# Re-weighting the round costs that interleave the chains with the scan, and per-site scratch for the norm aggregation

A Trainium2 kernel in raw Bass, reviewed for correctness before it was run.

## The reference

~~~python
import numpy as np
import jax
import jax.numpy as jnp
def _softmax(x, axis=-1):
    return jax.nn.softmax(x, axis=axis)
def _gelu(x):
    return jax.nn.gelu(x, approximate=True)
def _silu(x):
    return jax.nn.silu(x)
def _sigmoid(x):
    return jax.nn.sigmoid(x)
def _layernorm(x, axis=-1, eps=1e-05):
    m = jnp.mean(x, axis=axis, keepdims=True)
    v = jnp.var(x, axis=axis, keepdims=True)
    return (x - m) / jnp.sqrt(v + eps)
def _scatter_add(tgt, idx, src, axis=0):
    return tgt.at[idx].add(src)
def _segment_sum(src, seg, n):
    return jax.ops.segment_sum(src, seg, n)
kernel_name = 'mk_sandwich_d2_jaxref_r8_c7999a'
def setup_inputs(seed: int=0):
    np.random.seed(seed)
    _w = jnp.asarray
    def _L0_attn_setup():
        import jax, jax.numpy as jnp
        import numpy as np
        import math
        EMBED_DIM = 256
        HEAD_NUM = 2
        B, S = (2, 512)
        key = jax.random.key(seed)
        ks = jax.random.split(key, 9)
        bf16 = jnp.bfloat16
        d = EMBED_DIM
        scale = 1.0 / math.sqrt(d)
        base = jax.random.normal(ks[0], (B, S, d), dtype=bf16)
        def lin(k):
            kw, kb = jax.random.split(k)
            W = jax.random.uniform(kw, (d, d), dtype=jnp.float32, minval=-scale, maxval=scale).astype(bf16)
            b = jax.random.uniform(kb, (d,), dtype=jnp.float32, minval=-scale, maxval=scale).astype(bf16)
            return (W, b)
        Wq, bq = lin(ks[1])
        Wk, bk = lin(ks[2])
        Wv, bv = lin(ks[3])
        Wo, bo = lin(ks[4])
        return {'base': base, 'Wq': Wq, 'bq': bq, 'Wk': Wk, 'bk': bk, 'Wv': Wv, 'bv': bv, 'Wo': Wo, 'bo': bo}
    _L0_attn_in = _L0_attn_setup()
    def _L0_ffn_setup():
        import jax, jax.numpy as jnp
        import numpy as np
        B, S, DIM = (2, 256, 256)
        INTER = 176
        E = 8
        K = 2
        SHARED = 1
        ROUTE_SCALE = 1.0
        def _expert(xt, w1, w2, w3, cw=None):
            h = jax.nn.silu((xt @ w1.T).astype(jnp.float32)) * (xt @ w3.T).astype(jnp.float32)
            if cw is not None:
                h = cw[:, None] * h
            return h.astype(xt.dtype) @ w2.T
        key = jax.random.key(seed)
        ks = jax.random.split(key, 9)
        bf = lambda k, shape: (jax.random.normal(k, shape, dtype=jnp.float32) * 0.02).astype(jnp.bfloat16)
        return {'x': jax.random.normal(ks[0], (B, S, DIM), dtype=jnp.float32).astype(jnp.bfloat16), 'gate_w': jax.random.normal(ks[1], (E, DIM), dtype=jnp.float32) * 0.02, 'gate_b': jax.random.normal(ks[2], (E,), dtype=jnp.float32) * 0.01, 'w1': bf(ks[3], (E, INTER, DIM)), 'w2': bf(ks[4], (E, DIM, INTER)), 'w3': bf(ks[5], (E, INTER, DIM)), 'sw1': bf(ks[6], (SHARED * INTER, DIM)), 'sw2': bf(ks[7], (DIM, SHARED * INTER)), 'sw3': bf(ks[8], (SHARED * INTER, DIM))}
    _L0_ffn_in = _L0_ffn_setup()
    def _L1_attn_setup():
        import jax, jax.numpy as jnp
        import numpy as np
        D_MODEL = 256
        D_INNER = 512
        D_XB = 64
        D_STATE = 16
        D_CONV = 4
        DT_RANK = 128
        BATCH = 2
        SEQLEN = 128
        NXB = D_XB // D_STATE
        NC = D_INNER // D_STATE
        REP = NC // NXB
        DPG = D_INNER // NC
        def _mamba_fwd(hidden_states, W_in, W_dt, b_dt, conv_w, conv_b, A_log, D_param, W_out):
            b, l, _ = hidden_states.shape
            A = -jnp.exp(A_log)
            zxbcdt = hidden_states @ W_in.T
            splits = np.cumsum([D_INNER, D_XB, D_XB, D_INNER])
            z, x, Bm, Cm, dtl = jnp.split(zxbcdt, splits, axis=-1)
            dt_full = dtl @ W_dt.T + b_dt
            delta = jax.nn.softplus(dt_full + b_dt)
            x = x.transpose(0, 2, 1).reshape(b, NXB, D_STATE, l)
            x = jnp.repeat(x, REP, axis=1).reshape(b, D_INNER, l)
            x = jax.lax.conv_general_dilated(x, conv_w, (1,), [(D_CONV - 1, 0)], dimension_numbers=('NCH', 'OIH', 'NCH'), feature_group_count=D_INNER)
            x = jax.nn.silu(x + conv_b[None, :, None])
            Bg = jnp.repeat(Bm.reshape(b, l, NXB, D_STATE), REP, axis=2)
            Cg = Cm.reshape(b, l, NC, D_STATE)
            u_t = x.transpose(2, 0, 1)
            d_t = delta.transpose(1, 0, 2)
            B_t = Bg.transpose(1, 0, 2, 3)
            C_t = Cg.transpose(1, 0, 2, 3)
            A_g = A.reshape(NC, DPG, D_STATE)
            def step(state, inp):
                u, dlt, Bs, Cs = inp
                dA = jnp.exp(dlt.reshape(b, NC, DPG)[..., None] * A_g)
                du = (dlt * u).reshape(b, NC, DPG)
                state = dA * state + du[..., None] * Bs[:, :, None, :]
                y = jnp.einsum('bgdn,bgn->bgd', state, Cs).reshape(b, D_INNER)
                return (state, y)
            init = jnp.zeros((b, NC, DPG, D_STATE), jnp.float32)
            _, ys = jax.lax.scan(step, init, (u_t, d_t, B_t, C_t))
            y = ys.transpose(1, 0, 2)
            y = y + x.transpose(0, 2, 1) * D_param
            y = y * jax.nn.silu(z)
            return y @ W_out.T
        key = jax.random.key(seed)
        ks = jax.random.split(key, 8)
        s = 0.02
        hidden_states = jax.random.normal(ks[0], (BATCH, SEQLEN, D_MODEL), jnp.float32)
        W_in = jax.random.normal(ks[1], (2 * D_XB + 2 * D_INNER + DT_RANK, D_MODEL), jnp.float32) * s
        dt_std = DT_RANK ** (-0.5)
        W_dt = jax.random.uniform(ks[2], (D_INNER, DT_RANK), jnp.float32, -dt_std, dt_std)
        dt = jnp.exp(jax.random.uniform(ks[3], (D_INNER,), jnp.float32) * (np.log(0.1) - np.log(0.001)) + np.log(0.001))
        dt = jnp.clip(dt, 0.0001)
        b_dt = dt + jnp.log(-jnp.expm1(-dt))
        conv_w = jax.random.normal(ks[4], (D_INNER, 1, D_CONV), jnp.float32) * D_CONV ** (-0.5)
        conv_b = jnp.zeros((D_INNER,), jnp.float32)
        A_log = jnp.log(jnp.tile(jnp.arange(1, D_STATE + 1, dtype=jnp.float32), (D_INNER, 1)))
        D_param = jnp.ones((D_INNER,), jnp.float32)
        W_out = jax.random.normal(ks[5], (D_MODEL, D_INNER), jnp.float32) * s
        return dict(hidden_states=hidden_states, W_in=W_in, W_dt=W_dt, b_dt=b_dt, conv_w=conv_w, conv_b=conv_b, A_log=A_log, D_param=D_param, W_out=W_out)
    _L1_attn_in = _L1_attn_setup()
    def _L1_ffn_setup():
        import jax, jax.numpy as jnp
        import numpy as np
        DIM = 256
        HIDDEN = 1024
        GROUP = 64
        def _ternary_weight(w, group_size):
            wb = w.astype(jnp.bfloat16)
            wg = wb.reshape(-1, group_size)
            scale = jnp.clip(jnp.mean(jnp.abs(wg), axis=-1, keepdims=True), 1e-08, None)
            q = jnp.clip(jnp.round(wg / scale), -1.0, 1.0)
            qs = (q * scale).reshape(w.shape).astype(w.dtype)
            return w + jax.lax.stop_gradient(qs - w)
        def _rms_norm(x):
            eps = jnp.asarray(jnp.finfo(x.dtype).eps, x.dtype)
            ms = jnp.mean(jnp.square(x), axis=-1, keepdims=True)
            return x * jax.lax.rsqrt(ms + eps)
        key = jax.random.key(seed)
        k_x, k_fc, k_proj = jax.random.split(key, 3)
        x = jax.random.normal(k_x, (4, 512, DIM), dtype=jnp.float32)
        W_fc = jax.random.normal(k_fc, (HIDDEN, DIM), dtype=jnp.float32) / np.sqrt(DIM)
        W_proj = jax.random.normal(k_proj, (DIM, HIDDEN), dtype=jnp.float32) / np.sqrt(HIDDEN)
        return {'x': x, 'W_fc': W_fc, 'W_proj': W_proj}
    _L1_ffn_in = _L1_ffn_setup()
    _d = {'L0_attn_base': _L0_attn_in['base'], 'L0_attn_Wq': _L0_attn_in['Wq'], 'L0_attn_bq': _L0_attn_in['bq'], 'L0_attn_Wk': _L0_attn_in['Wk'], 'L0_attn_bk': _L0_attn_in['bk'], 'L0_attn_Wv': _L0_attn_in['Wv'], 'L0_attn_bv': _L0_attn_in['bv'], 'L0_attn_Wo': _L0_attn_in['Wo'], 'L0_attn_bo': _L0_attn_in['bo'], 'L0_ffn_gate_w': _L0_ffn_in['gate_w'], 'L0_ffn_gate_b': _L0_ffn_in['gate_b'], 'L0_ffn_w1': _L0_ffn_in['w1'], 'L0_ffn_w2': _L0_ffn_in['w2'], 'L0_ffn_w3': _L0_ffn_in['w3'], 'L0_ffn_sw1': _L0_ffn_in['sw1'], 'L0_ffn_sw2': _L0_ffn_in['sw2'], 'L0_ffn_sw3': _L0_ffn_in['sw3'], 'L1_attn_W_in': _L1_attn_in['W_in'], 'L1_attn_W_dt': _L1_attn_in['W_dt'], 'L1_attn_b_dt': _L1_attn_in['b_dt'], 'L1_attn_conv_w': _L1_attn_in['conv_w'], 'L1_attn_conv_b': _L1_attn_in['conv_b'], 'L1_attn_A_log': _L1_attn_in['A_log'], 'L1_attn_D_param': _L1_attn_in['D_param'], 'L1_attn_W_out': _L1_attn_in['W_out'], 'L1_ffn_W_fc': _L1_ffn_in['W_fc'], 'L1_ffn_W_proj': _L1_ffn_in['W_proj']}
    _x0 = _d['L0_attn_base']
    _d['L0_attn_base'] = jax.random.normal(jax.random.fold_in(jax.random.key(seed), 1), (8, 512, 256), dtype=_x0.dtype)
    del _x0
    return _d
def reference(L0_attn_base, L0_attn_Wq, L0_attn_bq, L0_attn_Wk, L0_attn_bk, L0_attn_Wv, L0_attn_bv, L0_attn_Wo, L0_attn_bo, L0_ffn_gate_w, L0_ffn_gate_b, L0_ffn_w1, L0_ffn_w2, L0_ffn_w3, L0_ffn_sw1, L0_ffn_sw2, L0_ffn_sw3, L1_attn_W_in, L1_attn_W_dt, L1_attn_b_dt, L1_attn_conv_w, L1_attn_conv_b, L1_attn_A_log, L1_attn_D_param, L1_attn_W_out, L1_ffn_W_fc, L1_ffn_W_proj):
    def _L0_attn_ref(base, Wq, bq, Wk, bk, Wv, bv, Wo, bo):
        import jax, jax.numpy as jnp
        import numpy as np
        import math
        EMBED_DIM = 256
        HEAD_NUM = 2
        B, S = (2, 512)
        H = HEAD_NUM
        b, s, d = base.shape
        hd = d // H
        relu = jax.nn.relu
        q = relu(base @ Wq.T + bq)
        k = relu(base @ Wk.T + bk)
        v = relu(base @ Wv.T + bv)
        def split_heads(x):
            return x.reshape(b, s, H, hd).transpose(0, 2, 1, 3)
        q, k, v = (split_heads(q), split_heads(k), split_heads(v))
        scale = 1.0 / math.sqrt(hd)
        scores = jnp.einsum('bhqd,bhkd->bhqk', q, k) * jnp.asarray(scale, q.dtype)
        attn = jax.nn.softmax(scores, axis=-1)
        y = jnp.einsum('bhqk,bhkd->bhqd', attn, v)
        y = y.transpose(0, 2, 1, 3).reshape(b, s, d)
        y = relu(y @ Wo.T + bo)
        return y.astype(base.dtype)
    def _L0_ffn_ref(x, gate_w, gate_b, w1, w2, w3, sw1, sw2, sw3):
        import jax, jax.numpy as jnp
        import numpy as np
        B, S, DIM = (2, 256, 256)
        INTER = 176
        E = 8
        K = 2
        SHARED = 1
        ROUTE_SCALE = 1.0
        def _expert(xt, w1, w2, w3, cw=None):
            h = jax.nn.silu((xt @ w1.T).astype(jnp.float32)) * (xt @ w3.T).astype(jnp.float32)
            if cw is not None:
                h = cw[:, None] * h
            return h.astype(xt.dtype) @ w2.T
        Bx, Sx, D = x.shape
        xt = x.reshape(-1, D)
        T = xt.shape[0]
        scores = xt.astype(jnp.float32) @ gate_w.T
        scores = jnp.sqrt(jax.nn.softplus(scores))
        biased = scores + gate_b
        _, idx = jax.lax.top_k(biased, K)
        weights = jnp.take_along_axis(scores, idx, axis=1) * ROUTE_SCALE
        cw = jnp.einsum('tk,tke->te', weights, jax.nn.one_hot(idx, E, dtype=jnp.float32))
        y = jnp.zeros((T, D), dtype=xt.dtype)
        for e in range(E):
            y = y + _expert(xt, w1[e], w2[e], w3[e], cw[:, e])
        z = _expert(xt, sw1, sw2, sw3)
        return (y + z).reshape(Bx, Sx, D)
    def _L1_attn_ref(hidden_states, W_in, W_dt, b_dt, conv_w, conv_b, A_log, D_param, W_out):
        import jax, jax.numpy as jnp
        import numpy as np
        D_MODEL = 256
        D_INNER = 512
        D_XB = 64
        D_STATE = 16
        D_CONV = 4
        DT_RANK = 128
        BATCH = 2
        SEQLEN = 128
        NXB = D_XB // D_STATE
        NC = D_INNER // D_STATE
        REP = NC // NXB
        DPG = D_INNER // NC
        def _mamba_fwd(hidden_states, W_in, W_dt, b_dt, conv_w, conv_b, A_log, D_param, W_out):
            b, l, _ = hidden_states.shape
            A = -jnp.exp(A_log)
            zxbcdt = hidden_states @ W_in.T
            splits = np.cumsum([D_INNER, D_XB, D_XB, D_INNER])
            z, x, Bm, Cm, dtl = jnp.split(zxbcdt, splits, axis=-1)
            dt_full = dtl @ W_dt.T + b_dt
            delta = jax.nn.softplus(dt_full + b_dt)
            x = x.transpose(0, 2, 1).reshape(b, NXB, D_STATE, l)
            x = jnp.repeat(x, REP, axis=1).reshape(b, D_INNER, l)
            x = jax.lax.conv_general_dilated(x, conv_w, (1,), [(D_CONV - 1, 0)], dimension_numbers=('NCH', 'OIH', 'NCH'), feature_group_count=D_INNER)
            x = jax.nn.silu(x + conv_b[None, :, None])
            Bg = jnp.repeat(Bm.reshape(b, l, NXB, D_STATE), REP, axis=2)
            Cg = Cm.reshape(b, l, NC, D_STATE)
            u_t = x.transpose(2, 0, 1)
            d_t = delta.transpose(1, 0, 2)
            B_t = Bg.transpose(1, 0, 2, 3)
            C_t = Cg.transpose(1, 0, 2, 3)
            A_g = A.reshape(NC, DPG, D_STATE)
            def step(state, inp):
                u, dlt, Bs, Cs = inp
                dA = jnp.exp(dlt.reshape(b, NC, DPG)[..., None] * A_g)
                du = (dlt * u).reshape(b, NC, DPG)
                state = dA * state + du[..., None] * Bs[:, :, None, :]
                y = jnp.einsum('bgdn,bgn->bgd', state, Cs).reshape(b, D_INNER)
                return (state, y)
            init = jnp.zeros((b, NC, DPG, D_STATE), jnp.float32)
            _, ys = jax.lax.scan(step, init, (u_t, d_t, B_t, C_t))
            y = ys.transpose(1, 0, 2)
            y = y + x.transpose(0, 2, 1) * D_param
            y = y * jax.nn.silu(z)
            return y @ W_out.T
        return _mamba_fwd(hidden_states, W_in, W_dt, b_dt, conv_w, conv_b, A_log, D_param, W_out)
    def _L1_ffn_ref(x, W_fc, W_proj):
        import jax, jax.numpy as jnp
        import numpy as np
        DIM = 256
        HIDDEN = 1024
        GROUP = 64
        def _ternary_weight(w, group_size):
            wb = w.astype(jnp.bfloat16)
            wg = wb.reshape(-1, group_size)
            scale = jnp.clip(jnp.mean(jnp.abs(wg), axis=-1, keepdims=True), 1e-08, None)
            q = jnp.clip(jnp.round(wg / scale), -1.0, 1.0)
            qs = (q * scale).reshape(w.shape).astype(w.dtype)
            return w + jax.lax.stop_gradient(qs - w)
        def _rms_norm(x):
            eps = jnp.asarray(jnp.finfo(x.dtype).eps, x.dtype)
            ms = jnp.mean(jnp.square(x), axis=-1, keepdims=True)
            return x * jax.lax.rsqrt(ms + eps)
        w1 = _ternary_weight(W_fc, GROUP)
        h = jnp.einsum('bsd,hd->bsh', x, w1)
        h = jnp.square(jax.nn.relu(h))
        hn = _rms_norm(h)
        w2 = _ternary_weight(W_proj, GROUP)
        return jnp.einsum('bsh,dh->bsd', hn, w2)
    x = L0_attn_base
    x = x + _layernorm(_L0_attn_ref(_layernorm(x, axis=-1), L0_attn_Wq, L0_attn_bq, L0_attn_Wk, L0_attn_bk, L0_attn_Wv, L0_attn_bv, L0_attn_Wo, L0_attn_bo), axis=-1)
    x = x + _layernorm(_L0_ffn_ref(_layernorm(x, axis=-1), L0_ffn_gate_w, L0_ffn_gate_b, L0_ffn_w1, L0_ffn_w2, L0_ffn_w3, L0_ffn_sw1, L0_ffn_sw2, L0_ffn_sw3), axis=-1)
    x = x + _layernorm(_L1_attn_ref(_layernorm(x, axis=-1), L1_attn_W_in, L1_attn_W_dt, L1_attn_b_dt, L1_attn_conv_w, L1_attn_conv_b, L1_attn_A_log, L1_attn_D_param, L1_attn_W_out), axis=-1)
    x = x + _layernorm(_L1_ffn_ref(_layernorm(x, axis=-1), L1_ffn_W_fc, L1_ffn_W_proj), axis=-1)
    return x
_drawn_inputs = setup_inputs
def setup_inputs(seed=0):
    import zlib
    import numpy as np
    out = dict(_drawn_inputs(seed))
    spreads = {'L1_attn_conv_b': (0.0, 0.1), 'L1_attn_D_param': (1.0, 0.2)}
    factors = {'L1_attn_W_dt': 8.0, 'L1_attn_b_dt': 7.433, 'L1_attn_A_log': 6.349}
    for name, (base, spread) in spreads.items():
        noise = np.random.default_rng([zlib.crc32(name.encode()), seed]).standard_normal(out[name].shape)
        drawn = base * np.exp(spread * noise) if base else spread * noise
        out[name] = jnp.asarray(drawn.astype(out[name].dtype))
    for name, factor in factors.items():
        out[name] = (out[name] * factor).astype(out[name].dtype)
    return out
~~~

## The kernel before

This version passed the check below.

Parts that the change does not touch are left out, as marked.

~~~python
from contextlib import ExitStack
import concourse.bass as bass
from concourse import mybir
F32 = mybir.dt.float32
BF16 = mybir.dt.bfloat16
ALU = mybir.AluOpType
ACT = mybir.ActivationFunctionType
AX = mybir.AxisListType
P = 128
NBATCH = 8
T = 512
NT = T // P
D = 256
KD = D // P
HEADS = 2
ATTN_SCALE = 0.08837890625
NEXP = 8
INTER = 176
ROUTED = NEXP * INTER
HID = ROUTED + INTER
MCH = (HID + P - 1) // P
RCH = ROUTED // P
LASTM = HID - (MCH - 1) * P
DIN = 512
CT = DIN // P
NST = 16
NXB = 4
Y_LAG = 5
TAPS = 4
FF = 1024
FM = FF // P
GROUP = 64
PER = 64
EPER = 2 * PER
LPER = 3 * PER
BPER = 4 * PER
LN_EPS = 1e-5
F32_EPS = 1.1920929e-07
ZC, XC, BC, CC, DC = 0, 512, 576, 640, 1152
WCOLS = 1280
XE, XB = 3, 4
C_BANK, CONV_BANK, D_BANK = (2, 1, 2, 0), (0, 2, 1, 0), (2, 1, 0, 2)
# ... lines 43 to 51 left out
def is_seq(s, n):
    return s.reg is None and s.n == n
def wait(eng, sem, value):
    if not (isinstance(value, int) and value <= 0):
        eng.wait_ge(sem, value)
def counted(eng, value):
# ... lines 58 to 74 left out
def pipelined(stages, items):
    placed = [(st[2] if len(st) > 2 else d, st[0], st[1]) for d, st in enumerate(stages)]
    depth = max(d for d, _, _ in placed)
    return [[(e, (name, i - d)) for d, e, name in reversed(placed) if 0 <= i - d < items]
            for i in range(items + depth)]
def placed_at(*steps):
    out = [[] for _ in range(1 + max(at for at, _, _ in steps))]
    for at, e, step in steps:
        out[at].append((e, step))
    return out
def early_rounds():
# ... lines 86 to 92 left out
    for i in range(4):
        b = begin[i]
        steps += [(b, "P", ("scores", 2 * i)), (b + 1, "A", ("raw", 2 * i)), (b + 2, "P", ("scores", 2 * i + 1)),
                  (b + 3, "A", ("raw", 2 * i + 1)), (b + 4, "V", ("scale", i)), (b + 5, "V", ("max", i)),
                  (b + 6, "V", ("shift", i)), (b + 7, "A", ("exp", i)), (b + 8, "V", ("sum", i)),
                  (b + 9, "V", ("recip", i)), (b + 10, "V", ("probs", i)),
                  (turn[i], "P", ("turn", i)), (turn[i] + 1, "A", ("turned", i))]
# ... lines 100 to 152 left out
            r[-2].append(("V", ("o", "stats0")))
    r += [[("V", "gram_pick"), ("V", ("o", "stats"))], [("V", "ms")], [("V", "rms_eps"), ("V", ("o", "aggr"))], [("G", "rms")],
          [("V", "o_r2")], [("V", "o_var")], [("V", ("o", "eps"))], [("G", ("o", "rstd"))], [("V", "o_scale")],
          [("V", ("o", "shift"))], [("A", ("o", "apply"))], [("G", ("o", "add"))], [("S", "store")]]
    return r
def gate_rounds():
    r = []
    for i in range(CT):
        r += [[("P", ("z", i))], [("A", ("z_tanh", i))], [("V", ("z_silu", i))]]
        if i > 0:
            r[-3].append(("V", ("gated_y", i - 1)))
    return r
def quant_rounds():
    r = []
    for w in range(2):
        r += [[(e, (n, w))] for e, n in (("S", "load"), ("V", "cast"), ("V", "abs"), ("V", "sum"), ("V", "mean"),
                                         ("V", "clip"), ("V", "above"), ("V", "below"), ("V", "plus"), ("V", "minus"),
                                         ("V", "sign"), ("V", "scale"))]
        for h in range(2):
            r += [[("P", ("turn", 2 * w + h))], [("A", ("turned", 2 * w + h))]]
    return r
EARLY, LATE, BACK, QUANT, GATE = early_rounds(), late_rounds(), back_rounds(), quant_rounds(), gate_rounds()
COST = {
    "x_turn": 8, "x_turned": 12, "qk": 10, "qk_out": 7, "v": 6, "v_out": 7, "scores": 5, "raw": 7, "scale": 5, "max": 13,
    "shift": 6, "exp": 15, "probs": 6, "turn": 8, "turned": 11, "pv": 10, "pv_out": 7, "wo": 6, "wo_out": 7,
    "y_turn": 8, "y_turned": 12, "gate": 20, "gate_root": 55, "gate_log": 14, "cw_turn": 6, "cw_turned": 7,
    "up1": 6, "up3": 6, "tanh": 7, "weigh": 4, "silu": 7, "weighted": 7, "gated": 7, "down": 12, "h_turn": 8,
    "h_turned": 12, "dt": 15, "bm": 15, "dt_out": 7, "b_turn": 6, "b_turned": 12, "c": 15, "c_out": 7, "xs": 15, "x4": 24,
    "conv": 10, "x_tanh": 8, "x_one": 7, "u": 8, "d": 10, "d_abs": 14, "d_exp": 7, "d_log": 14, "d_round": 5, "d_fix": 7,
    "d_sum": 7, "delta": 14, "du": 14, "stats": 17, "stats0": 9, "center": 10, "divide": 10, "rstd": 10, "root": 10,
    "apply": 20, "add": 24, "wout": 25, "w_out": 7, "f_turn": 8, "f_turned": 7, "fc": 20, "relu": 7, "square": 7,
    "proj": 40, "gram": 24, "p_out": 6, "gram_pick": 8, "ms": 7, "rms": 10, "z": 15, "z_tanh": 7, "z_silu": 7,
    "gated_y": 8, "store": 8, "load": 60,
}
HOP = 4
OWN = 3
def cost(rnd):
    def of(step):
        name = step if isinstance(step, str) else step[1] if isinstance(step[1], str) else step[0]
        return COST.get(name, OWN)
    return HOP + max([OWN] + [sum(of(step) for e, step in rnd if e == engine) for engine in "PAGV"])
def place_of(rounds, step):
    return next(k for k, rnd in enumerate(rounds) if any(st == step for _, st in rnd))
def places(rounds):
    at = {}
    for r in rounds:
        for e, step in r:
            at.setdefault(e, {})[step] = len(at.get(e, {})) + 1
    return at
EARLY_AT, LATE_AT, BACK_AT, QUANT_AT = places(EARLY), places(LATE), places(GATE + BACK), places(QUANT)
assert all(len(at) <= EPER for at in EARLY_AT.values()) and all(len(at) <= LPER for at in LATE_AT.values())
assert all(len(at) <= BPER for at in BACK_AT.values())
EARLY_BANK = {("qk", 0): "x_turned", ("qk", 1): ("qk_out", 0), ("qk", 2): ("qk_out", 1), ("qk", 3): ("qk_out", 2),
              ("v", 0): ("qk_out", 3), ("v", 1): ("v_out", 0), ("scores", 0): ("v_out", 1), ("scores", 1): ("raw", 0),
              ("scores", 2): ("raw", 1), ("scores", 3): ("raw", 2), ("turn", 0): ("raw", 3), ("scores", 4): ("turned", 0),
              ("scores", 5): ("raw", 4), ("turn", 1): ("raw", 5), ("pv", 0): ("turned", 1), ("scores", 6): ("pv_out", 0),
              ("scores", 7): ("raw", 6), ("turn", 2): ("raw", 7), ("turn", 3): ("turned", 2), ("pv", 1): ("turned", 3),
              ("wo", 0): ("pv_out", 1), ("wo", 1): ("wo_out", 0), "y_turn": ("wo_out", 1), "gate": "y_turned",
              "cw_turn": "gate_abs"}
def sandwich(nc, base, wqT, bq, wkT, b_k, wvT, bv, woT, bo, gateT, gate_b, w1T, w3T, w2T, winT, wdtT, b_dt,
             conv_w, conv_b, a_log, d_param, woutT, w_fc, w_proj, ident, tri, sel_e, sel_n, out):
    c_rows = nc.dram_tensor("c_rows", [2, CT, P, T], F32).ap()
    ctx = ExitStack()
    with ctx:
        def sb(name, shape, dt=F32):
            return ctx.enter_context(nc.sbuf_tensor(name, shape, dt))
        def sem(name):
            return ctx.enter_context(nc.semaphore(name))
        wq, wk, wv, wo = (sb(n, [P, KD, D], BF16) for n in ("wq", "wk", "wv", "wo"))
        bqk = sb("bqk", [P, 2, HEADS], BF16)
        bqk_f = sb("bqk_f", [P, 2, HEADS])
        bvo = sb("bvo", [P, 2, D], BF16)
        wg_f = sb("wg_f", [P, KD, NEXP])
        wg_r = sb("wg_r", [P, KD, NEXP])
        wg = sb("wg", [P, KD, 3, NEXP], BF16)
# ... lines 228 to 260 left out
        NC, NDA, NDB, NS, NP = 5, 4, 2, 3, 4
# ... lines 262 to 266 left out
        def view(arena, at, shape, dt=F32):
# ... lines 268 to 272 left out
            if dt != F32:
                v = v.bitcast(dt)
            if len(shape) == 1:
                return v
            names = "abcd"[:len(shape)]
            return v.rearrange(f"p ({' '.join(names)}) -> p {' '.join(names)}", **dict(zip(names[1:], shape[1:])))
        qT = view(arena_e, 0, [HEADS, T], BF16)
        yT = qT
# ... lines 281 to 286 left out
        yo = view(arena_e, 3072, [NT, D], BF16)
        ranks = x_in[:].rearrange("p t d -> p (t d)").bitcast(F32).rearrange(
            "p (a t i j) -> p a t i j", a=2, t=NT, i=NEXP)
        g_gt, g_eq = ranks[:, 0], ranks[:, 1]
        hm = view(arena_l, 0, [MCH, T], BF16)
        gs = view(arena_l, 3328, [2, T])
        dtl = view(arena_l, 0, [T])
        bp = view(arena_l, 512, [NT, 2, 2, 64], BF16)
        br = view(arena_l, 1024, [NT, 64])
        d_q = view(arena_l, 512, [2, T])
        cs = view(arena_l, 1536, [2, T])
        x4 = view(arena_l, 2560, [2, T])
        def d_t(i):
            return view(arena_l, 3584 + T * i if i < 2 else 2560 + T * (i - 2), [T])
        x3 = view(arena_b, 0, [NT, D])
        x3T = view(arena_b, 1024, [KD, T])
        po = view(arena_b, 1024, [NT, D + P])
        hf = view(arena_b, 2560, [FM, T])
        tn = view(arena_b, 2560, [NT, D])
        zs = view(arena_b, 4608, [CT, T])
        st_f = view(arena_b, 0, [2048])
        st_b = view(arena_b, 2048, [2048], BF16)
        st_a = view(arena_b, 3072, [2048], BF16)
        st_q = view(arena_b, 4096, [2048], BF16)
        win_f = c_all[:].rearrange("p a t -> p (a t)").rearrange("p (k n) -> p k n", k=KD)
        win_r = u[:].rearrange("p a b t -> p (a b t)")[:, 0:KD * WCOLS].rearrange("p (k n) -> p k n", k=KD)
        taps = delta[:, 0, :].rearrange("p (c s h r) -> p c s h r", c=CT, s=TAPS, h=2)
        mask = du[:, 0, 0:NST]
        sites = ["x", "a", "y", "m", "h", "w", "f", "o"]
        st6 = {s: sb(f"st_{s}", [P, NT, 6]) for s in sites}
        mv = {s: sb(f"mv_{s}", [P, NT, 2]) for s in sites}
        ve = {s: sb(f"ve_{s}", [P, NT]) for s in "mhwfo"}
        rs = {s: sb(f"rs_{s}", [P, NT]) for s in "mhwfo"}
        sh = {s: sb(f"sh_{s}", [P, NT]) for s in "mhwfo"}
        carrier = sb("carrier", [P, 1])
        mb, vb, sd, ri = ({s: sb(f"{n}_{s}", [P, NT], dt) for s in "xay"}
                          for n, dt in (("mb", BF16), ("vb", BF16), ("sd", BF16), ("ri", F32)))
        esb = sb("esb", [P, 4, 2], BF16)
        hf4 = sb("hf4", [P, NT])
        mx = sb("mx", [P, 4, 2])
        es = sb("es", [P, 4, 2])
        er = sb("er", [P, 4, 2])
        g_ab, g_rl, g_t, g_l, g_q, g_c, g_s, g_sp, g_sc, g_bi, g_rk, cw = (
            sb(f"g{i}", [P, NT, NEXP]) for i in range(12))
        cwr = sb("cwr", [P, NT, NEXP])
        cwp = sb("cwp", [P, NT, 3 * NEXP], BF16)
        rms_s, rms_e, rms_r, r2, o_v, o_s = (sb(f"rm{i}", [P, NT]) for i in range(6))
        qsum, qthr, qnth = (sb(f"q{i}", [P, 32]) for i in range(3))
        qms, qsc = (sb(f"qb{i}", [P, 32], BF16) for i in range(2))
        ps_b = ctx.enter_context(nc.psum_tensor("ps_b", [P, 2, T], F32))
        ps_y = ctx.enter_context(nc.psum_tensor("ps_y", [P, T], F32))
        ps_x = ctx.enter_context(nc.psum_tensor("ps_x", [P, 5, T], F32))
        def xb(i):
            return ps_x[:, i, :].bitcast(BF16)
        early = {e: sem(f"early_{n}_done") for e, n in zip("PAVG", ("pe", "act", "dve", "pool"))}
        late = {e: sem(f"late_{n}_done") for e, n in zip("PAVG", ("pe", "act", "dve", "pool"))}
        back = {e: sem(f"back_{n}_done") for e, n in zip("PAVG", ("pe", "act", "dve", "pool"))}
        x_loaded = sem("x_loaded")
        c_stored = [sem(f"c_stored{i}") for i in range(2)]
        out_stored = sem("out_stored")
        b_spread = sem("b_spread")
        driven = sem("driven")
        decayed = sem("decayed")
        scanned = sem("scanned")
        multiplied = sem("multiplied")
        reduced = sem("reduced")
        y_taken = sem("y_taken")
        c_spread = [sem(f"c_spread{i}") for i in range(8)]
        w_ident = sem("w_ident")
# ... lines 356 to 368 left out
        ready_conv = sem("ready_conv")
        quant = {e: sem(f"quant_{n}_done") for e, n in zip("PAVS", ("pe", "act", "dve", "dma"))}
        ATTN_N, GATE_N, MOE_N, SSM_N = 8, 5, 4, 5
        def ea(s, e, step):
# ... lines 373 to 379 left out
        def last_inc(at, e, step, ins, sems, per):
            n = len(at[e])
            ins.then_inc(sems[e], per - n + 1 if at[e][step] == n else 1)
        def e_done(e, step, ins):
# ... lines 384 to 425 left out
        def early_pe(eng, s, step):
# ... lines 427 to 435 left out
            elif name == "qk":
                if i == 0 and is_seq(s, 0):
                    eng.wait_ge(w_attn, 16 * ATTN_N)
                h, w = i // 2, (wq, wk)[i % 2]
# ... lines 440 to 485 left out
        def late_pe(eng, s, step):
            name, i = parts_of(step)
            if name == "up1" or name == "up3":
                c = (i + RCH) % MCH
                m = LASTM if c == MCH - 1 else P
                if i == 0 and name == "up1":
                    eng.wait_ge(early["A"], ea(s, "A", "y_turned"))
                    wait(eng, late["A"], s.count(LPER, 0))
# ... lines 494 to 552 left out
            elif name == "conv":
                if i == 0 and is_seq(s, 0):
                    eng.wait_ge(ready_conv, 1)
                eng.wait_ge(late["A"], la(s, "A", (("c_out", 3), ("c_out", 2), ("x4", 1), ("x4", 1))[i]))
# ... lines 557 to 562 left out
            elif name == "d":
                if i == 0 and is_seq(s, 0):
                    eng.wait_ge(w_ssm, 16 * SSM_N)
                if i < 3:
# ... lines 567 to 571 left out
        def back_pe(eng, s, step):
# ... lines 573 to 597 left out
            elif name == "fc":
                if i == 0 and is_seq(s, 0):
                    eng.wait_ge(quant["A"], 4)
                eng.wait_ge(back["A"], bk(s, "A", ("f_turned", 1) if i == 0 else ("relu", i - 1)))
# ... lines 602 to 614 left out
        def scan_pe(eng, s, j, part):
            n = j + 1
            if part == 1 and 0 <= n < PER:
                if n == 0:
                    eng.wait_ge(late["A"], la(s, "A", "b_turned"))
# ... lines 620 to 771 left out
                eng.wait_ge(back["P"], bk(s, "P", ("fc", i)))
                ins = act(hf[:, i, :], ps_x[:, XB, :], ACT.Relu)
            elif name == "square":
                eng.wait_ge(back["A"], bk(s, "A", ("relu", i)))
                ins = act(hf[:, i, :], hf[:, i, :], ACT.Square)
            elif name == "p_out":
                eng.wait_ge(back["P"], bk(s, "P", ("gram", i)))
                ins = nc.scalar.copy(po[:, i, :], ps_x[:, XB, 0:D + P])
            b_done("A", step, ins)
        def scan_act(eng, s, j, part):
            n = j + 1
            if part == 0 and 0 <= n < PER:
                ct, st = n // NST, n % NST
                if st == 0:
                    eng.wait_ge(late["G"], la(s, "G", ("delta", ct)))
                if n == 0 and is_seq(s, 0):
                    eng.wait_ge(ready_in, 1)
                wait(eng, scanned, s.count(PER, n - NDA + 1))
                nc.scalar.activation(decay[:, n % NDA, :], delta[:, slot(s, ct), :], ACT.Exp,
                                     scale=a_neg[:, ct, st:st + 1]).then_inc(decayed, 1)
        def early_dve(eng, s, step):
            name, i = parts_of(step)
            ts, tt, stt = nc.vector.tensor_scalar, nc.vector.tensor_tensor, nc.vector.scalar_tensor_tensor
            src = {"x": x_in, "a": yo, "y": x1[:, s.par]}
            def own(prev):
                eng.wait_ge(early["V"], ea(s, "V", prev))
            if i == "stats":
                if name == "x":
                    eng.wait_ge(x_loaded, s.count(PER, PER))
                else:
                    own("wo_relu" if name == "a" else ("a", "add"))
                ins = norm_stats(name, lambda t: src[name][:, t, :])
            elif i == "aggr":
                own((name, "stats"))
                nc.vector.memset(carrier[:], 0.0)
                ins = norm_aggr(name)
            elif i == "round":
                own((name, "aggr"))
                nc.vector.tensor_copy(mb[name][:], mv[name][:, :, 0])
                ins = nc.vector.tensor_copy(vb[name][:], mv[name][:, :, 1])
            elif i == "eps16":
                own((name, "round"))
                ins = ts(vb[name][:], vb[name][:], LN_EPS, None, ALU.add)
            elif i == "center":
                if name == "x":
                    wait(eng, early["P"], s.count(EPER, 0))
                for t in range(NT):
                    ins = ts(xe[:, t, :], src[name][:, t, :], mb[name][:, t:t + 1], None, ALU.subtract)
            elif i == "inverse":
                eng.wait_ge(early["G"], ea(s, "G", (name, "root")))
                ins = nc.vector.reciprocal(ri[name][:], sd[name][:])
            elif i == "divide":
                own((name, "inverse"))
                for t in range(NT):
                    ins = ts(xe[:, t, :], xe[:, t, :], ri[name][:, t:t + 1], None, ALU.mult)
            elif i == "add":
                own(("a", "divide"))
                ins = tt(x1[:, s.par], x_in[:], xe, ALU.add)
            elif name == "qk_bias":
                eng.wait_ge(early["A"], ea(s, "A", ("qk_out", 2 * i + 1)))
                for j, dst in enumerate((qT, kT)):
                    ins = ts(dst[:, i, :], dst[:, i, :], bqk_f[:, j, i:i + 1], 0.0, ALU.add, ALU.max)
            elif name in ("v_bias", "wo_bias"):
                eng.wait_ge(early["A"], ea(s, "A", ("v_out" if name == "v_bias" else "wo_out", 1)))
                dst, j = (vv, 0) if name == "v_bias" else (yo, 1)
                ins = tt(dst, dst, bvo[:, j:j + 1, :].broadcast_to([P, NT, D]), ALU.add)
            elif name in ("v_relu", "wo_relu"):
                own("v_bias" if name == "v_relu" else "wo_bias")
                dst = (vv if name == "v_relu" else yo).rearrange("p t d -> p (t d)")
                ins = ts(dst, dst, 0.0, None, ALU.max)
            elif name == "scale":
                eng.wait_ge(early["A"], ea(s, "A", ("raw", 2 * i + 1)))
                e = ee[:, i % 2].rearrange("p j k -> p (j k)")
                ins = ts(e, e, ATTN_SCALE, None, ALU.mult)
            elif name == "max":
                own(("scale", i))
                ins = nc.vector.tensor_reduce(mx[:, i, :], ee[:, i % 2], AX.X, ALU.max)
            elif name == "shift":
                own(("max", i))
                for j in range(2):
                    ins = ts(ee[:, i % 2, j, :], ee[:, i % 2, j, :], mx[:, i, j:j + 1], None, ALU.subtract)
            elif name == "sum":
                eng.wait_ge(early["A"], ea(s, "A", ("exp", i)))
                ins = nc.vector.tensor_copy(esb[:, i, :], es[:, i, :])
            elif name == "recip":
                own(("sum", i))
                ins = nc.vector.reciprocal(er[:, i, :], esb[:, i, :])
            elif name == "probs":
# ... lines 860 to 893 left out
                ins = nc.vector.tensor_reduce(g_rk[:], g_gt, AX.X, ALU.add)
            elif name == "gate_pick":
                own("gate_rank")
                ins = stt(cw[:], g_rk[:], 2.0, g_sc[:], ALU.is_lt, ALU.mult)
            elif name == "cw_hi":
                own("gate_pick")
                ins = nc.vector.tensor_copy(cwp[:, :, 0:NEXP], cw[:])
            elif name == "cw_rest":
                own("cw_hi")
                ins = tt(cwr[:], cw[:], cwp[:, :, 0:NEXP], ALU.subtract)
            elif name == "cw_mid":
                own("cw_rest")
                ins = nc.vector.tensor_copy(cwp[:, :, NEXP:2 * NEXP], cwr[:])
            elif name == "cw_lo":
                own("cw_mid")
                ins = tt(cwp[:, :, 2 * NEXP:3 * NEXP], cwr[:], cwp[:, :, NEXP:2 * NEXP], ALU.subtract)
            e_done("V", step, ins)
        def late_dve(eng, s, step):
            name, i = parts_of(step)
            ts, tt, stt = nc.vector.tensor_scalar, nc.vector.tensor_tensor, nc.vector.scalar_tensor_tensor
            src = {"m": lambda t: half_bank(t // 2, t), "h": lambda t: x2[:, s.par, t, :]}
            def own(prev):
                eng.wait_ge(late["V"], la(s, "V", prev))
            if i == "stats":
                if name == "m":
                    eng.wait_ge(late["P"], la(s, "P", ("down", NT - 1)))
                else:
                    own(("m", "add"))
                ins = norm_stats(name, src[name], range(2 if name == "m" else 0, NT))
            elif i == "stats0":
                eng.wait_ge(late["P"], la(s, "P", ("down", 1)))
                ins = norm_stats(name, src[name], range(2))
            elif i == "aggr":
                own((name, "stats"))
                nc.vector.memset(carrier[:], 0.0)
                ins = norm_aggr(name)
            elif i == "eps":
                own((name, "aggr"))
                ins = norm_eps(name)
            elif i == "shift":
                eng.wait_ge(late["G"], la(s, "G", (name, "rstd")))
                ins = norm_shift(name, rs[name])
            elif i == "add":
                eng.wait_ge(late["A"], la(s, "A", ("m", "apply")))
                wait(eng, back["G"], s.count(BPER, BACK_AT["G"][("w", "add")] - 2 * BPER))
                ins = tt(x2[:, s.par], x1[:, s.par], xn[:], ALU.add)
            elif name in ("silu", "weighted", "gated"):
                c = (i + RCH) % MCH
                shared = c >= RCH
                m = LASTM if c == MCH - 1 else P
                g = gs[0:m, i % 2, :]
                if name == "silu":
                    eng.wait_ge(late["A"], la(s, "A", ("tanh", i)))
                    ins = stt(g, g, 1.0, ps_x[0:m, 0, :], ALU.add, ALU.mult)
                elif name == "weighted":
                    own(("silu", i))
                    eng.wait_ge(late["P"], la(s, "P", ("weigh", i)))
                    ins = tt(g, g, ps_x[:, 2, :], ALU.mult)
                else:
                    own(("silu" if shared else "weighted", i))
                    eng.wait_ge(late["P"], la(s, "P", ("up3", i)))
                    if i == 0:
                        for k in range(2):
                            wait(eng, c_stored[k], s.count(PER, 0))
                    if shared:
                        ins = stt(hm[0:m, c, :], g, 0.5, ps_x[0:m, 1, :], ALU.mult, ALU.mult)
                    else:
                        ins = tt(hm[:, c, :], g, ps_x[:, 1, :], ALU.mult)
            elif name == "x4_zero":
# ... lines 963 to 982 left out
                ins = stt(u[:, s.par, i, :], ps_x[:, CONV_BANK[i], :], cb[:, i:i + 1], u[:, s.par, i, :],
                          ALU.add, ALU.mult)
            elif name == "d_round":
                eng.wait_ge(late["A"], la(s, "A", ("d_exp", i)))
                ins = ts(d_q[:, i % 2, :], d_t(i), 1.0, -1.0, ALU.add, ALU.add)
            elif name == "d_fix":
                own(("d_round", i))
                ins = tt(d_q[:, i % 2, :], d_t(i), d_q[:, i % 2, :], ALU.subtract)
            elif name == "d_sum":
                own(("d_fix", i))
                eng.wait_ge(late["A"], la(s, "A", ("d_log", i)))
                ins = tt(du[:, slot(s, i), :], du[:, slot(s, i), :], d_q[:, i % 2, :], ALU.add)
            l_done("V", step, ins)
        def b_psum():
            return ps_x[:, 1, 0:NT * 64].rearrange("p (t a b n) -> p t a b n", t=NT, a=2, b=2)
        def b_part(part):
            return bp[:, :, :, :, part * NST:(part + 1) * NST]
        def back_dve(eng, s, step):
            name, i = parts_of(step)
            ts, tt, stt = nc.vector.tensor_scalar, nc.vector.tensor_tensor, nc.vector.scalar_tensor_tensor
            src = {"w": lambda t: tn[:, t, :], "f": lambda t: x3[:, t, :], "o": lambda t: po[:, t, 0:D]}
            def own(prev):
                eng.wait_ge(back["V"], bk(s, "V", prev))
            if i == "stats":
                if name == "f":
                    eng.wait_ge(back["G"], bk(s, "G", ("w", "add")))
                else:
                    eng.wait_ge(back["A"], bk(s, "A", ("w_out", 1) if name == "w" else ("p_out", NT - 1)))
                ins = norm_stats(name, src[name], range(2 if name == "o" else 0, NT))
            elif i == "stats0":
                eng.wait_ge(back["A"], bk(s, "A", ("p_out", 1)))
                ins = norm_stats(name, src[name], range(2))
            elif i == "aggr":
                own((name, "stats"))
                nc.vector.memset(carrier[:], 0.0)
                ins = norm_aggr(name)
            elif i == "eps":
                if name == "o":
                    own("o_var")
                    ins = ts(ve["o"][:], o_v[:], LN_EPS, None, ALU.add)
                else:
                    own((name, "aggr"))
                    ins = norm_eps(name)
            elif i == "shift":
                if name == "o":
                    own("o_scale")
                eng.wait_ge(back["G"], bk(s, "G", (name, "rstd")))
                ins = norm_shift(name, o_s if name == "o" else rs[name])
            elif name == "z_silu":
                eng.wait_ge(back["A"], bk(s, "A", ("z_tanh", i)))
                ins = stt(zs[:, i, :], zs[:, i, :], 1.0, ps_x[:, XB, :], ALU.add, ALU.mult)
            elif name == "gated_y":
                own(("z_silu", i))
                eng.wait_ge(y_taken, s.count(PER, NST * (i + 1)))
                ins = tt(u[:, s.par, i, :], u[:, s.par, i, :], zs[:, i, :], ALU.mult)
            elif name == "gram_pick":
                eng.wait_ge(back["A"], bk(s, "A", ("p_out", NT - 1)))
                ins = tt(po[:, :, D:D + P], po[:, :, D:D + P],
                         idf[:].rearrange("p (o n) -> p o n", o=1).broadcast_to([P, NT, P]), ALU.mult)
            elif name == "ms":
                own("gram_pick")
                ins = nc.vector.tensor_reduce(rms_s[:], po[:, :, D:D + P], AX.X, ALU.add)
            elif name == "rms_eps":
                own("ms")
                ins = ts(rms_e[:], rms_s[:], 1.0 / FF, F32_EPS, ALU.mult, ALU.add)
            elif name == "o_r2":
                eng.wait_ge(back["G"], bk(s, "G", "rms"))
                ins = tt(r2[:], rms_r[:], rms_r[:], ALU.mult)
            elif name == "o_var":
# ... lines 1052 to 1057 left out
        def scan_dve(eng, s, j, part):
            n = j - 1
            if part == 0 and 0 <= n < PER:
                eng.wait_ge(decayed, s.count(PER, n + 1))
                eng.wait_ge(driven, s.count(PER, n + 1))
                wait(eng, multiplied, s.count(PER, n + 1 - NS if n >= NS else 0))
                nc.vector.tensor_tensor_scan(state[:, n % NS, :], decay[:, n % NDA, :], ps_b[:, n % NDB, :], 0.0,
                                             ALU.mult, ALU.add).then_inc(scanned, 1)
            if part == 1 and 0 <= j < PER:
                ct = j // NST
                if j % NST == 0:
# ... lines 1069 to 1072 left out
            n = j - (Y_LAG if j < PER else 4)
            if part == 1 and 0 <= n < PER and n % NST == NST - 1:
                ct = n // NST
                eng.wait_ge(reduced, s.count(PER, n + 1))
                nc.vector.scalar_tensor_tensor(u[:, s.par, ct, :], u[:, s.par, ct, :], dpar[:, ct:ct + 1], ps_y[:],
                                               ALU.mult, ALU.add).then_inc(y_taken, NST)
        def scan_pool(eng, s, j, part):
            n = j - 2
            if part == 0 and 0 <= n < PER:
                eng.wait_ge(c_spread[n % 8], s.count(2 * PER, 16 * (n // 8 + 1)))
                wait(eng, reduced, s.count(PER, n + 1 - NP))
# ... lines 1084 to 1130 left out
        def early_sync(eng, s, step):
            if s.reg is None and s.n == NBATCH - 1:
                return
            eng.wait_ge(early["V"], ea(s, "V", "gate_rank"))
# ... lines 1135 to 1160 left out
        def quant_step(e, eng, step):
# ... lines 1162 to 1178 left out
            elif name == "abs":
                own("cast")
                ins = nc.vector.scalar_tensor_tensor(st_a, st_b, -1.0, st_b, ALU.mult, ALU.max)
            elif name == "sum":
                own("abs")
                ins = nc.vector.tensor_reduce(qsum[:], groups(st_a), AX.X, ALU.add)
            elif name == "mean":
                own("sum")
                ins = ts(qms[:], qsum[:], 1.0 / GROUP, None, ALU.mult)
            elif name == "clip":
                own("mean")
                ins = ts(qsc[:], qms[:], 1e-8, None, ALU.max)
            elif name == "above":
                own("clip")
# ... lines 1193 to 1197 left out
                own("below")
                ins = tt(groups(st_a), groups(st_b), spread32(qthr), ALU.is_gt)
            elif name == "minus":
                own("plus")
                if w == 1:
                    eng.wait_ge(quant["P"], 2)
                ins = tt(groups(st_q), groups(st_b), spread32(qnth), ALU.is_lt)
            elif name == "sign":
                own("minus")
                ins = tt(st_q, st_a, st_q, ALU.subtract)
            elif name == "scale":
                own("sign")
                ins = tt(groups(st_q), groups(st_q), spread32(qsc), ALU.mult)
            elif name == "turn":
                eng.wait_ge(quant["V"], QUANT_AT["V"][("scale", w // 2)])
                if w > 0:
                    eng.wait_ge(quant["A"], w)
                h = w % 2
                for a in range(8):
                    at = a * D + h * P if w < 2 else h * FF + a * P
                    ins = nc.tensor.transpose(xb(XB)[:, a * P:(a + 1) * P], st_q[:, at:at + P], idb[:])
            elif name == "turned":
                eng.wait_ge(quant["P"], w + 1)
                h = w % 2
                if w < 2:
                    ins = nc.scalar.copy(fcT[:, h, :], xb(XB))
                else:
                    ins = nc.scalar.copy(pjT[:, :, h * P:(h + 1) * P], xb(XB).rearrange("p (m d) -> p m d", m=FM))
            ins.then_inc(quant[e], 1)
        STEPS = range(-1, PER + 4)
        SLOTS = [(j, part, 1.0 if 0 <= j <= PER else 0.25) for j in STEPS for part in range(3)]
        def tagged(kind, s, rounds):
            return [[(kind, s, who, step) for who, step in rnd] for rnd in rounds]
        def in_slots(chain, weights):
            costs = [cost([(who, step) for _, _, who, step in rnd]) for rnd in chain]
            out, k, upto, begin = [[] for _ in weights], 0, weights[0], 0.0
            for rnd, c in zip(chain, costs):
                while begin >= upto and k < len(weights) - 1:
                    k += 1
                    upto += weights[k]
                out[k] += rnd
                begin += c * sum(weights) / sum(costs)
            return out
        def run_steps(e, eng, fns, steps):
            for kind, s, who, step in steps:
                if who == e:
                    if kind == "quant":
                        quant_step(e, eng, step)
                    else:
                        fns[kind](eng, s, step)
        def alone(e, eng, fns, chain, extra=None):
            for k, rnd in enumerate(chain):
                run_steps(e, eng, fns, rnd)
                if extra is not None:
                    extra(k)
        def together(e, eng, fns, *chains):
            weights = [1.0] * max(len(chain) for chain in chains)
            spread = [in_slots(chain, weights) for chain in chains]
            for k in range(len(weights)):
                for slots in spread:
                    run_steps(e, eng, fns, slots[k])
        def iteration(e, eng, fns, s, first=False):
            weights = [w for _, _, w in SLOTS]
            left = NBATCH - 1 - s.n if s.reg is None else 2
            chains = []
            if left >= 1:
                chains.append(in_slots(tagged("late", s.moved(1), LATE), weights))
            if left >= 2:
                chains.append(in_slots(tagged("early", s.moved(2), EARLY), weights))
# ... lines 1267 to 1272 left out
        LOOPED = (NBATCH - 3) // 2
# ... lines 1274 to 1394 left out
def kernel(**inputs):
# ... lines 1396 to 1424 left out
    args = [nc.dram_tensor(k, a.shape, mybir.dt.from_np(a.dtype), kind="ExternalInput").ap() for k, a in arrays.items()]
    args.append(nc.dram_tensor("out_0", (NBATCH, T, D), F32, kind="ExternalOutput").ap())
# ... lines 1427 to 1430 left out
~~~

## The change

The slot placer now prices a round by how it hands off. A round that stays on the single engine of the round before it pays `SAME = 1`, and every other round pays `CROSS = 10`, in place of a flat `HOP = 4`. This should spread the early, late and back chains over the scan slots closer to their true latency. The small `carrier` tile written before each aggregation becomes one tile per norm site, so aggregations of different chains that now fall close together no longer write the same bytes.

~~~diff
--- before.py
+++ after.py
@@ -183,15 +183,16 @@
     "apply": 20, "add": 24, "wout": 25, "w_out": 7, "f_turn": 8, "f_turned": 7, "fc": 20, "relu": 7, "square": 7,
     "proj": 40, "gram": 24, "p_out": 6, "gram_pick": 8, "ms": 7, "rms": 10, "z": 15, "z_tanh": 7, "z_silu": 7,
     "gated_y": 8, "store": 8, "load": 60,
 }
-HOP = 4
+CROSS, SAME = 10, 1
 OWN = 3
-def cost(rnd):
+def cost(rnd, behind):
     def of(step):
         name = step if isinstance(step, str) else step[1] if isinstance(step[1], str) else step[0]
         return COST.get(name, OWN)
-    return HOP + max([OWN] + [sum(of(step) for e, step in rnd if e == engine) for engine in "PAGV"])
+    same = {e for e, _ in rnd} == {e for e, _ in behind} and len({e for e, _ in rnd}) == 1
+    return (SAME if same else CROSS) + max([OWN] + [sum(of(step) for e, step in rnd if e == engine) for engine in "PAGV"])
 def place_of(rounds, step):
     return next(k for k, rnd in enumerate(rounds) if any(st == step for _, st in rnd))
 def places(rounds):
     at = {}
@@ -317,9 +318,9 @@
         mv = {s: sb(f"mv_{s}", [P, NT, 2]) for s in sites}
         ve = {s: sb(f"ve_{s}", [P, NT]) for s in "mhwfo"}
         rs = {s: sb(f"rs_{s}", [P, NT]) for s in "mhwfo"}
         sh = {s: sb(f"sh_{s}", [P, NT]) for s in "mhwfo"}
-        carrier = sb("carrier", [P, 1])
+        carrier = {s: sb(f"carrier_{s}", [P, 1]) for s in sites}
         mb, vb, sd, ri = ({s: sb(f"{n}_{s}", [P, NT], dt) for s in "xay"}
                           for n, dt in (("mb", BF16), ("vb", BF16), ("sd", BF16), ("ri", F32)))
         esb = sb("esb", [P, 4, 2], BF16)
         hf4 = sb("hf4", [P, NT])
@@ -802,9 +803,9 @@
                     own("wo_relu" if name == "a" else ("a", "add"))
                 ins = norm_stats(name, lambda t: src[name][:, t, :])
             elif i == "aggr":
                 own((name, "stats"))
-                nc.vector.memset(carrier[:], 0.0)
+                nc.vector.memset(carrier[name][:], 0.0)
                 ins = norm_aggr(name)
             elif i == "round":
                 own((name, "aggr"))
                 nc.vector.tensor_copy(mb[name][:], mv[name][:, :, 0])
@@ -924,9 +925,9 @@
                 eng.wait_ge(late["P"], la(s, "P", ("down", 1)))
                 ins = norm_stats(name, src[name], range(2))
             elif i == "aggr":
                 own((name, "stats"))
-                nc.vector.memset(carrier[:], 0.0)
+                nc.vector.memset(carrier[name][:], 0.0)
                 ins = norm_aggr(name)
             elif i == "eps":
                 own((name, "aggr"))
                 ins = norm_eps(name)
@@ -1013,9 +1014,9 @@
                 eng.wait_ge(back["A"], bk(s, "A", ("p_out", 1)))
                 ins = norm_stats(name, src[name], range(2))
             elif i == "aggr":
                 own((name, "stats"))
-                nc.vector.memset(carrier[:], 0.0)
+                nc.vector.memset(carrier[name][:], 0.0)
                 ins = norm_aggr(name)
             elif i == "eps":
                 if name == "o":
                     own("o_var")
@@ -1228,9 +1229,10 @@
         SLOTS = [(j, part, 1.0 if 0 <= j <= PER else 0.25) for j in STEPS for part in range(3)]
         def tagged(kind, s, rounds):
             return [[(kind, s, who, step) for who, step in rnd] for rnd in rounds]
         def in_slots(chain, weights):
-            costs = [cost([(who, step) for _, _, who, step in rnd]) for rnd in chain]
+            plain = [[(who, step) for _, _, who, step in rnd] for rnd in chain]
+            costs = [cost(rnd, behind) for rnd, behind in zip(plain, [[]] + plain)]
             out, k, upto, begin = [[] for _ in weights], 0, weights[0], 0.0
             for rnd, c in zip(chain, costs):
                 while begin >= upto and k < len(weights) - 1:
                     k += 1
~~~

## The check

The check is the build for the chip, then a run in the instruction-level simulator with its race detector on. The run must end, and the outputs must be finite and agree with the reference within bounds. The ways it can end:

A. it passes
B. a data race: two accesses to the same memory (SBUF, PSUM or DRAM) that nothing orders, a PSUM bank conflict among them
C. a semaphore race: a wait that different increments can meet, or an increment or clear that is not ordered with a wait and can change what the wait sees
D. deadlock or hang: instructions wait on each other for ever, whether the build finds the cycle, the simulator stops, or the run times out
E. NaN or inf turns up in an output or on the way
F. wrong values: finite, but they differ from the reference by more than the check allows
G. a read of memory that was never written or still holds another tile's data, or an access out of bounds
H. the build refuses the kernel: no space, an operand or instruction that the hardware rules do not allow, or a check of the builder such as low-precision accumulation
I. the chip stops the program with an error

## The review, before the run

The change leaves arithmetic, operand shapes and semaphore totals alone. It changes which slot each round lands in, and so the order in which steps of different chains meet on one engine. `in_slots` never reorders rounds inside a chain, so counts from `places` and `last_inc` still hold. What can break is cross-chain: a wait on a step now placed later, or an ordering that only came from the old interleaving.

**Deadlock.** All engines walk the same slot list. A cycle needs a wait on something later in that list. SLOTS weigh 3 × (0.25 + 65 + 0.75) = 198.

- `gated_y` on V waits for `y_taken`, which V itself raises in the scan, so a wrong order would hang. For i = 0, 1, 2 the raise is at j = 20, 36, 52, part 1. Those are fractions 0.31, 0.55 and 0.80.
  - Gate rounds now cost 25 + 17 + 17 = 59 per i, 236 in all.
  - The first iteration is the tightest, if quantisation fills the front of that chain. QUANT costs 2 × (13 + 13 + 36 + 6 + 78) = 292; `load` is on S and is not counted beyond OWN.
  - `z` 1, 2, 3 then begin at 351/528 = 0.66, 410/528 = 0.78 and 469/528 = 0.89. All are late enough.
  - With the long BACK in front the margins grow.
- `d_log` and `d_sum` write `du` slots the scan still uses. Slot (s, 2) is last read near j = 47, fraction about 0.72. The decay tail of LATE starts at an estimated 0.8 or later. The larger hop weighs the many cheaper rounds before it more, so the tail does not move earlier.
- `("m", "add")` waits for `back["G"]` at `("w", "add")` of two sequences before. That add sits near 0.15 of its chain; the waiter sits near 0.45 of LATE.

**Carrier.** The memset has no increment of its own. The following `norm_aggr` increments V, and `own((name, "aggr"))` or a later V step waits on it. With one shared tile, an aggregation of another chain could write it before that wait. With `carrier[name]` the next writer is the same site one sequence later, after `round`, `eps` or `o_var`. No visible code reads it. All three visible uses were converted, and `sites` covers x, a, y, m, h, w, f, o.

**Other shared memory.** `ps_x` banks split by chain: XE for early, 0 to 2 for late, XB for quant, gate and back. `ps_b` and `ps_y` belong to the scan, so new interleavings create no bank sharing. The Trainium skill's PSUM page makes a shared bank and quadrant the hazard, and none is added. `st6`, `mv`, `ve`, `rs` and `sh` are already per site. `x1`, `x2` and `u` alternate by `s.par`. A rewrite of `x2` has the explicit wait above. Since `("w", "add")` follows the output projection, that wait also covers the old readers of `u` for later late steps.

**Same-engine reads after writes.** Cheap V rounds now pack into one slot. Visible dependent steps carry `own(...)` or wait on a semaphore that implies it. `center` has no `own`, but the `own` of `eps16` already covers `round` if it precedes it, as the names suggest.

**Python.** `zip(plain, [[]] + plain)` pairs each round with its predecessor; the first sees an empty set and pays CROSS. Only one call of `cost` is visible.

**Space.** Seven extra [P, 1] fp32 tiles add 28 bytes per partition, or a few hundred with padding. SBUF is packed through arenas, so this is not free, but it is small. No numerics or initialisation change.

**Least trust:** the unseen waits and setup steps that `together` and `iteration` interleave under the new weights. An ordering there that came only from the old placement would show up as a race.

A 0.85, B 0.06, C 0.01, D 0.04, E 0.005, F 0.01, G 0.005, H 0.015, I 0.005

Forecast: A

## The result

The version passed the check. It also gave the right result on a Trainium2 chip.

## An earlier try

An earlier version of this change failed with a data race:

~~~text
RaceCondition: Single-core race (core 0)
WRITE(carrier) without proper synchronization with prior op WRITE(carrier) which is DVE instruction #1022, but this WRITE is only synchronized with DVE instructions through #1020.
Prior Instruction I-14641 : DVE Memset wait:S[back_dve_done]>=R[DVE_tmp_14638] out=[dt.float32@carrier_set:[[1, 128], [1, 1]]] mode=Const constant=0 
Current Instruction I-14653 : DVE Memset wait:S[early_dve_done]>=R[DVE_tmp_14650] out=[dt.float32@carrier_set:[[1, 128], [1, 1]]] mode=Const constant=0 
~~~

From that version to this one:

~~~diff
--- before.py
+++ after.py
@@ -313,19 +313,19 @@
         win_r = u[:].rearrange("p a b t -> p (a b t)")[:, 0:KD * WCOLS].rearrange("p (k n) -> p k n", k=KD)
         taps = delta[:, 0, :].rearrange("p (c s h r) -> p c s h r", c=CT, s=TAPS, h=2)
         mask = du[:, 0, 0:NST]
         sites = ["x", "a", "y", "m", "h", "w", "f", "o"]
         st6 = {s: sb(f"st_{s}", [P, NT, 6]) for s in sites}
         mv = {s: sb(f"mv_{s}", [P, NT, 2]) for s in sites}
         ve = {s: sb(f"ve_{s}", [P, NT]) for s in "mhwfo"}
         rs = {s: sb(f"rs_{s}", [P, NT]) for s in "mhwfo"}
         sh = {s: sb(f"sh_{s}", [P, NT]) for s in "mhwfo"}
-        carrier = sb("carrier", [P, 1])
+        carrier = {s: sb(f"carrier_{s}", [P, 1]) for s in sites}
         mb, vb, sd, ri = ({s: sb(f"{n}_{s}", [P, NT], dt) for s in "xay"}
                           for n, dt in (("mb", BF16), ("vb", BF16), ("sd", BF16), ("ri", F32)))
         esb = sb("esb", [P, 4, 2], BF16)
         hf4 = sb("hf4", [P, NT])
         mx = sb("mx", [P, 4, 2])
         es = sb("es", [P, 4, 2])
         er = sb("er", [P, 4, 2])
         g_ab, g_rl, g_t, g_l, g_q, g_c, g_s, g_sp, g_sc, g_bi, g_rk, cw = (
             sb(f"g{i}", [P, NT, NEXP]) for i in range(12))
@@ -798,19 +798,19 @@
                 eng.wait_ge(early["V"], ea(s, "V", prev))
             if i == "stats":
                 if name == "x":
                     eng.wait_ge(x_loaded, s.count(PER, PER))
                 else:
                     own("wo_relu" if name == "a" else ("a", "add"))
                 ins = norm_stats(name, lambda t: src[name][:, t, :])
             elif i == "aggr":
                 own((name, "stats"))
-                nc.vector.memset(carrier[:], 0.0)
+                nc.vector.memset(carrier[name][:], 0.0)
                 ins = norm_aggr(name)
             elif i == "round":
                 own((name, "aggr"))
                 nc.vector.tensor_copy(mb[name][:], mv[name][:, :, 0])
                 ins = nc.vector.tensor_copy(vb[name][:], mv[name][:, :, 1])
             elif i == "eps16":
                 own((name, "round"))
                 ins = ts(vb[name][:], vb[name][:], LN_EPS, None, ALU.add)
             elif i == "center":
@@ -920,19 +920,19 @@
                     eng.wait_ge(late["P"], la(s, "P", ("down", NT - 1)))
                 else:
                     own(("m", "add"))
                 ins = norm_stats(name, src[name], range(2 if name == "m" else 0, NT))
             elif i == "stats0":
                 eng.wait_ge(late["P"], la(s, "P", ("down", 1)))
                 ins = norm_stats(name, src[name], range(2))
             elif i == "aggr":
                 own((name, "stats"))
-                nc.vector.memset(carrier[:], 0.0)
+                nc.vector.memset(carrier[name][:], 0.0)
                 ins = norm_aggr(name)
             elif i == "eps":
                 own((name, "aggr"))
                 ins = norm_eps(name)
             elif i == "shift":
                 eng.wait_ge(late["G"], la(s, "G", (name, "rstd")))
                 ins = norm_shift(name, rs[name])
             elif i == "add":
                 eng.wait_ge(late["A"], la(s, "A", ("m", "apply")))
@@ -1009,19 +1009,19 @@
                     eng.wait_ge(back["G"], bk(s, "G", ("w", "add")))
                 else:
                     eng.wait_ge(back["A"], bk(s, "A", ("w_out", 1) if name == "w" else ("p_out", NT - 1)))
                 ins = norm_stats(name, src[name], range(2 if name == "o" else 0, NT))
             elif i == "stats0":
                 eng.wait_ge(back["A"], bk(s, "A", ("p_out", 1)))
                 ins = norm_stats(name, src[name], range(2))
             elif i == "aggr":
                 own((name, "stats"))
-                nc.vector.memset(carrier[:], 0.0)
+                nc.vector.memset(carrier[name][:], 0.0)
                 ins = norm_aggr(name)
             elif i == "eps":
                 if name == "o":
                     own("o_var")
                     ins = ts(ve["o"][:], o_v[:], LN_EPS, None, ALU.add)
                 else:
                     own((name, "aggr"))
                     ins = norm_eps(name)
             elif i == "shift":
~~~

## Why

**The carrier.** The earlier try decides this point. It differs from the passing version only in `carrier`: the costs were already `CROSS, SAME = 10, 1`, and all eight sites wrote one tile. The detector stopped on two DVE memsets of that tile, one waiting on `back_dve_done` and the next on `early_dve_done`. The first was DVE instruction #1022, and the second was synchronised only through #1020.

The reason is in the code. Each memset follows `own((name, "stats"))`, which waits on its own chain's semaphore, `early["V"]`, `late["V"]` or `back["V"]`. That wait says nothing about another chain's newer memset. The memset has no increment of its own, so for V's next memset it counts as finished only through a later increment on V that V's own waits cover, or through an explicit drain. Both memsets store 0.0 and sit on the same engine, and the detector still called it a race.

The version before the change, with `HOP = 4` and one tile, passed. The new costs exposed a sharing that the old placement had left unreported. Which wait covered it there is not shown.

With `carrier = {s: sb(f"carrier_{s}", [P, 1]) for s in sites}` the next writer of a tile is the same site, one sequence later, in the same chain. Its wait on `stats` needs a count that already includes the earlier `aggr`, because the padding in `last_inc` gives each sequence a fixed total per chain. The sites x, a and y belong to early, m and h to late, w, f and o to back.

A dict that mapped every site to one tile would bring the earlier try back. One tile per chain should also hold, by the same counting (not run). A memset left as `carrier[:]` would index a dict with a slice and should stop the build (not run).

**`gated_y` against the scan.** V runs both the waiter, `eng.wait_ge(y_taken, s.count(PER, NST * (i + 1)))`, and the holder, the multiply-add in `scan_dve` that ends in `then_inc(y_taken, NST)`. Were the waiter first in V's order, V would wait for a step behind it in its own queue.

The tightest case worked out is a first chain made of QUANT then GATE, which the left-out lines of `iteration` do not confirm.

- Costs before: QUANT 280 and GATE 164, so `z` 3, whose round holds `gated_y` 2, begins at 403/444, about 0.91 of the chain.
- Costs after: 292 and 236, so it begins at 469/528, about 0.89, or slot weight 175.9 of 198.
- The raise for n = 47 comes at j = 52, part 1, at weight 157.75.

In this assumed chain the step did move earlier, and some 18 slots remain. A cost table that shrank the rounds in front of GATE in its chain much against GATE could push the waiter in front of its holder (not run).

**Reuse across sequences.** `x2` alternates by `s.par`, and its rewrite carries `wait(eng, back["G"], s.count(BPER, BACK_AT["G"][("w", "add")] - 2 * BPER))`. This is a count, so the new placement can delay it but cannot skip it.

**Counts.** `in_slots` appends rounds in chain order, so the tables from `places` still match the increments. A cost function cannot alter a semaphore total.

**Space.** Seven more [P, 1] tiles were accepted by the build.

**Not settled.** The evidence does not show which back site and which early site met. It also does not show how close the left-out waits of the late chain come to the scan, or whether the new costs make the kernel faster.

## On a chip

This version also gave the right result on a Trainium2 chip; no timing is shown for the new costs. In general, two DVE operations with no wait between them are a silicon matter too, since the Trainium skill's "VectorE: DVE Perf Modes" page reports stale same-engine reads without a semaphore; that page measures reads after writes, and nothing shown measures two writes of the same constant.

## The review in hindsight

The review was right. The step that decided it was: "With one shared tile, an aggregation of another chain could write it before that wait." The earlier try shows exactly this between a back and an early memset. The review then checked that all three uses were converted and that each tile's next writer is the same site.

One step was weaker. "The decay tail of LATE starts at an estimated 0.8 or later" was not worked from printed lines, and "the tail does not move earlier" rests on the larger hop alone, although `SAME = 1` makes other rounds cheaper. For `gated_y` the review gave only the new positions. Working out the old ones as well (0.91 against 0.89 for `z` 3 in a first chain of QUANT then GATE) would have shown that in that chain those steps move towards the scan and by how much.

## What to carry to other kernels

When a change only alters where steps are placed, list every buffer that two independently counted chains both touch, small scratch tiles included. A wait on one chain's semaphore does not order another chain's access issued after the step waited for, even on the same engine and even when both store the same constant. Give each chain or site its own tile and check the waits between that tile's own uses, or add a wait that covers the other chain's accesses, reads included. An earlier pass with a shared tile may hold only for the old placement.
